# A change to a kernel

A Trainium2 kernel in Tile. Each change is traced through the code before it is run; then its result is given, and at the end why.

## The inputs

From the reference program:

~~~python
kernel_name = 'mk_adaln_d2_jaxref_r8_c41b63'
~~~

The reference program's inputs, by name, type and shape:

~~~text
L0_attn_x: float32 [8, 512, 128]
L0_attn_Wq: float32 [128, 128]
L0_attn_bq: float32 [128]
L0_attn_Aq: float32 [8, 128]
L0_attn_Bq: float32 [128, 8]
L0_attn_Wk: float32 [128, 128]
L0_attn_bk: float32 [128]
L0_attn_Ak: float32 [8, 128]
L0_attn_Bk: float32 [128, 8]
L0_attn_Wv: float32 [128, 128]
L0_attn_bv: float32 [128]
L0_attn_Av: float32 [8, 128]
L0_attn_Bv: float32 [128, 8]
L0_attn_Wo: float32 [128, 128]
L0_attn_bo: float32 [128]
L0_attn_Ao: float32 [8, 128]
L0_attn_Bo: float32 [128, 8]
L0_ffn_w_router: float32 [8, 128]
L0_ffn_W1: float32 [8, 512, 128]
L0_ffn_b1: float32 [8, 512]
L0_ffn_W2: float32 [8, 128, 512]
L0_ffn_b2: float32 [8, 128]
L0_ffn_Ws1: float32 [512, 128]
L0_ffn_bs1: float32 [512]
L0_ffn_Ws2: float32 [128, 512]
L0_ffn_bs2: float32 [128]
L0_c: float32 [8, 128]
L0_wmod: float32 [128, 768]
L1_attn_conv_w: float32 [128, 1, 4]
L1_attn_conv_b: float32 [128]
L1_attn_Win: float32 [128, 80]
L1_attn_b_in: float32 [80]
L1_attn_Wout: float32 [16, 128]
L1_attn_b_out: float32 [128]
L1_attn_A_log: float32 [16]
L1_ffn_dw_kernel: float32 [128, 1, 3]
L1_ffn_dw_bias: float32 [128]
L1_ffn_pw_w: float32 [128, 128]
L1_ffn_pw_b: float32 [128]
L1_ffn_router_w: float32 [8, 128]
L1_ffn_router_b: float32 [8]
L1_ffn_expert_w: float32 [8, 128, 128]
L1_ffn_expert_b: float32 [8, 128]
L1_ffn_out_w: float32 [128, 128]
L1_ffn_out_b: float32 [128]
L1_ffn_norm_w: float32 [128]
L1_ffn_ff_down_w: float32 [32, 128]
L1_ffn_ff_down_b: float32 [32]
L1_ffn_ff_up_w: float32 [128, 32]
L1_ffn_ff_up_b: float32 [128]
L1_c: float32 [8, 128]
L1_wmod: float32 [128, 768]
~~~

## The kernel

This version passes the check below. Parts that the changes do not touch are left out, as marked.

~~~python
import math
from contextlib import ExitStack
import concourse.bass as bass
import concourse.tile as tile
from concourse import mybir
from concourse.masks import make_identity
from concourse._compat import with_exitstack
from concourse.bass import IndirectOffsetOnAxis
FP = mybir.dt.float32
I32 = mybir.dt.int32
U32 = mybir.dt.uint32
AF = mybir.ActivationFunctionType
ALU = mybir.AluOpType
AX = mybir.AxisListType
PSUM = bass.MemoryType.PSUM
B, S, D = 8, 512, 128
P = 128
NC4 = S // P
NT = B * NC4
NE, NF = 8, 4
# ... lines 21 to 25 left out
BLK = 256
PB = (6, 2)
PC = tuple(n * NC4 for n in PB)
CAP = tuple(n * S for n in PB)
NBLK = tuple(2 * n * S // BLK + NE - 1 for n in PB)
def home(b):
    return (0, b) if b < PB[0] else (1, b - PB[0])
# ... lines 33 to 44 left out
        self.engine, self.pin = engine, pin
# ... lines 46 to 69 left out
):
    nc = tc.nc
    V, A, G, T, Q = nc.vector, nc.scalar, nc.gpsimd, nc.tensor, nc.sync
    const = ctx.enter_context(tc.tile_pool(name="const", bufs=1))
    stat = ctx.enter_context(tc.tile_pool(name="stat", bufs=4))
# ... lines 75 to 77 left out
        return const.tile(shape, FP, tag=name, name=name)
# ... lines 79 to 81 left out
    for b in range(B):
        xb = ct([P, NC4, D], f"x{b}")
        nc.sync.dma_start(out=xb, in_=x_in[b].rearrange("(c p) d -> p c d", p=P))
        xs.append(xb)
    ident = ct([P, P], "ident")
# ... lines 87 to 117 left out
    def col(name, i=0, n=1):
        a = COLS[name][0] + i
        return pc[:, a : a + n]
# ... lines 121 to 124 left out
    tri = ct([P, NE, NE], "tri")
# ... lines 126 to 128 left out
    ones = ct([P, P], "ones")
    V.memset(ones, 1.0)
    before = ct([P, P], "before")
# ... lines 132 to 158 left out
    ga_rows = ct([P, B, D], "ga_rows")
# ... lines 160 to 162 left out
    with tc.tile_pool(name="ps0", bufs=3, space=PSUM) as ps0:
# ... lines 164 to 217 left out
    def modulate(dst, pt, mod, ks, kc, b):
        A.activation(
# ... lines 220 to 222 left out
            bias=mod[:, ks, b : b + 1],
            scale=mod[:, kc, b : b + 1],
# ... lines 225 to 240 left out
    def ranks(p, pool, on):
        shape = [P, NC4, NE, NE]
        pj = p.unsqueeze(2).to_broadcast(shape)
        pe = p.unsqueeze(3).to_broadcast(shape)
        gt = pool.tile(shape, FP, tag="rk_gt", name="rk_gt", bufs=1)
        eq = pool.tile(shape, FP, tag="rk_eq", name="rk_eq", bufs=1)
        V.tensor_tensor(gt, pj, pe, ALU.is_gt)
        V.tensor_tensor(eq, pj, pe, ALU.is_equal)
        G.tensor_tensor(eq, eq, tri.unsqueeze(1).to_broadcast(shape), ALU.mult)
        on.tensor_tensor(gt, gt, eq, ALU.add)
        rk = pool.tile([P, NC4, NE], FP, tag="rk", name="rk")
        if on is V:
            V.tensor_reduce(rk, gt, AX.X, ALU.add)
        else:
            folded(rk, gt)
        return rk
    def bc8(t):
        return t.unsqueeze(2).to_broadcast([P, NC4, NE])
    def root_begin(r, var, eps, scale=None, on=None):
# ... lines 260 to 273 left out
    dram = ctx.enter_context(tc.tile_pool(name="rows", bufs=1, space=bass.MemoryType.DRAM))
    x_rows = [dram.tile([NE * CAP[h], D], FP, tag=f"x_rows{h}", name=f"x_rows{h}") for h in range(2)]
    y_rows = [dram.tile([NBLK[h] * BLK, D], FP, tag=f"y_rows{h}", name=f"y_rows{h}") for h in range(2)]
    g_rows = [dram.tile([NE, S], FP, tag=f"g_rows{b}", name=f"g_rows{b}") for b in range(B)]
# ... lines 278 to 287 left out
    pin = tc.keep_in_program_order
    V, A, G, Q = (InOrder(e, pin) for e in (V, A, G, Q))
# ... lines 290 to 292 left out
    with tc.tile_pool(name="at", bufs=2) as at, tc.tile_pool(name="sc", bufs=4, space=PSUM) as psc, tc.tile_pool(
        name="mx", bufs=2, space=PSUM
    ) as pmx:
# ... lines 296 to 303 left out
        def pair(name):
            return pmx.tile([P, 2, S], FP, tag="mx", name=name)
        def bank(name):
            return psc.tile([P, NC4, P], FP, tag="sc", name=name)
        def flat(ps):
            return ps.rearrange("p c t -> p (c t)")
# ... lines 310 to 340 left out
        def values(b):
            ht = batch[b]["ht"]
            ps = bank("pv")
# ... lines 344 to 385 left out
        def scores(t, half):
# ... lines 387 to 389 left out
            for i in range(2):
                j = 2 * half + i
                r = 32 * j
                ps = flat(bank("ps"))
                pin(
                    T.matmul(
                        ps, lhsT=kt[r : r + 32, kc * P : (kc + 1) * P], rhs=qt[r : r + 32, :], start=True, stop=True
# ... lines 397 to 405 left out
        def weigh(g, qc):
            b, m = g // 4, g % 4
            q = slice(P * qc, P * qc + P)
            ps = bank("av")
# ... lines 410 to 436 left out
        def channels_back(b):
# ... lines 438 to 443 left out
            wo = at.tile([P, D], FP, tag="wo", name="wo")
# ... lines 445 to 456 left out
        after = {}
# ... lines 458 to 496 left out
        def tokens(b, step):
# ... lines 498 to 504 left out
            elif step <= NC4:
# ... lines 506 to 508 left out
                A.activation(
# ... lines 510 to 512 left out
                    bias=chosen["nm"][:, c : c + 1],
                    scale=rs2[:, b * NC4 + c : b * NC4 + c + 1],
# ... lines 515 to 528 left out
        def route(b):
            h, j = home(b)
            hh, i4 = half[h], slice(NC4 * j, NC4 * j + NC4)
# ... lines 532 to 539 left out
        def choose(b, step):
            h, j = home(b)
            hh, i4 = half[h], slice(NC4 * j, NC4 * j + NC4)
# ... lines 543 to 549 left out
            elif step == 2:
                sm = stat.tile([P, NC4], FP, tag="sm4", name="sm4")
                V.tensor_reduce(sm, pr, AX.X, ALU.add)
                V.reciprocal(sm, sm)
                G.tensor_tensor(pr, pr, bc8(sm), ALU.mult)
            elif step == 3:
                chosen["rk"] = ranks(pr, fr, G)
            else:
                rk = chosen.pop("rk")
                sel = chosen[b] = fr.tile([P, NC4, NE], FP, tag="sel", name="sel")
                V.tensor_scalar(sel, rk, 2.0, None, ALU.is_lt)
                which = hh["which"][:, :, i4, :]
                for k in range(2):
                    V.tensor_scalar(which[:, k, :, :], rk, float(k), None, ALU.is_equal)
                G.tensor_tensor(hh["gate"][:, i4, 0:NE], sel, pr, ALU.mult)
                tmp = fr.tile([P, 2, NC4, NE], FP, tag="tmp", name="tmp")
                G.tensor_tensor(tmp, which, pr.unsqueeze(1).to_broadcast([P, 2, NC4, NE]), ALU.mult)
                folded(hh["gates"][:, :, i4], tmp)
        def place(b, step):
            h, j = home(b)
            hh, i4 = half[h], slice(NC4 * j, NC4 * j + NC4)
            if step == 0:
                sel = chosen[b]
                ps = bank("pcount")
                counts = [ps[:, k, 0 : NC4 * NE] for k in range(2)]
                for m, dst in zip((before, ones), counts):
                    pin(T.matmul(dst, lhsT=m, rhs=sel.rearrange("p c e -> p (c e)"), start=True, stop=True))
                cnt = fr.tile([P, 2, NC4 * NE], FP, tag="cnt", name="cnt")
                A.copy(cnt, ps[:, 0:2, 0 : NC4 * NE])
                chosen["cnt"] = cnt
            elif step == 1:
                cnt = chosen.pop("cnt")
                ahead, tot = (cnt[:, k, :].rearrange("p (c e) -> p e c", e=NE) for k in range(2))
                nxt = hh["next"]
# ... lines 584 to 587 left out
            else:
                inc = chosen.pop("inc")
                tmp = fr.tile([P, 2, NC4, NE], FP, tag="tmp", name="tmp")
                at_e = inc.rearrange("p e c -> p c e").unsqueeze(1).to_broadcast([P, 2, NC4, NE])
                G.tensor_tensor(tmp, hh["which"][:, :, i4, :], at_e, ALU.mult)
                folded(hh["xrows"][:, :, i4], tmp)
                ux = chosen["ux", b] = fr.tile([P, 2, NC4], U32, tag="ux", name="ux")
                G.tensor_copy(ux, hh["xrows"][:, :, i4])
        def scatter(b, n):
            h, _ = home(b)
# ... lines 598 to 608 left out
        def table(h, step):
            hh, n, j = half[h], NBLK[h], CAP[h] // BLK
            shape = [P, n, NE]
            def tt(m, name):
                return fr.tile([P, NBLK[0] * NE], FP, tag=name, name=name, bufs=1)[:, 0:m]
            if step == 0:
                own = stat.tile([P, NE], FP, tag="own", name="own")
                V.scalar_tensor_tensor(own, count[:, 0:NE], -float(CAP[h]), hh["next"], ALU.mult, ALU.add)
                cmp = tt(NE * j, "cmp").rearrange("p (e j) -> p e j", j=j)
                steps = stat.tile([P, CAP[0] // BLK], FP, tag="steps", name="steps")[:, 0:j]
                V.tensor_scalar(steps, count[:, 0:j], float(BLK), None, ALU.mult)
                V.tensor_tensor(
                    cmp,
                    own.unsqueeze(2).to_broadcast([P, NE, j]),
                    steps.unsqueeze(1).to_broadcast([P, NE, j]),
                    ALU.is_gt,
                )
                ends = stat.tile([P, NE], FP, tag="ends", name="ends")
                V.tensor_reduce(ends, cmp, AX.X, ALU.add)
                cmp = tt(NE * NE, "cmp").rearrange("p (e j) -> p e j", j=NE)
                V.tensor_tensor(cmp, ends.unsqueeze(1).to_broadcast([P, NE, NE]), tri, ALU.mult)
                ahead = stat.tile([P, NE], FP, tag="ahead", name="ahead")
                V.tensor_reduce(ahead, cmp, AX.X, ALU.add)
                V.tensor_tensor(ends, ends, ahead, ALU.add)
                V.tensor_scalar(ahead, ahead, float(BLK), None, ALU.mult)
                V.scalar_tensor_tensor(hh["shift"], count[:, 0:NE], -float(CAP[h]), ahead, ALU.mult, ALU.add)
                blocks["ends"] = ends
            elif step == 1:
                cmb = blocks["cmb"] = tt(n * NE, "cmb").rearrange("p (n e) -> p n e", e=NE)
                V.tensor_tensor(
                    cmb,
                    count[:, 0:n].unsqueeze(2).to_broadcast(shape),
                    blocks.pop("ends").unsqueeze(1).to_broadcast(shape),
# ... lines 642 to 644 left out
                V.tensor_reduce(of, cmb, AX.X, ALU.add)
                V.tensor_scalar(of, of, float(NE - 1), None, ALU.min)
                V.tensor_copy(hh["of"], of)
                V.tensor_tensor(
                    cmb, of.unsqueeze(2).to_broadcast(shape), count[:, 0:NE].unsqueeze(1).to_broadcast(shape), ALU.is_equal
                )
            elif step == 2:
                wide = tt(n * NE, "wide").rearrange("p (n e) -> p n e", e=NE)
                V.tensor_tensor(wide, blocks["cmb"], hh["shift"].unsqueeze(1).to_broadcast(shape), ALU.mult)
                row0 = tt(n, "of")
                V.tensor_reduce(row0, wide, AX.X, ALU.add)
                V.scalar_tensor_tensor(row0, count[:, 0:n], float(BLK), row0, ALU.mult, ALU.subtract)
                V.tensor_scalar(row0, row0, float(NE * CAP[h] - BLK), None, ALU.min)
                V.tensor_copy(hh["row0"], row0)
            else:
                f = step - 3
                wide = tt(n * NE, "wide").rearrange("p (n e) -> p n e", e=NE)
                b1 = col("b1", 0, NE * NF).rearrange("p (e f) -> p f e", f=NF)
                G.tensor_tensor(wide, blocks["cmb"], b1[:, f : f + 1, :].to_broadcast(shape), ALU.mult)
                folded(hh["bias"][:, :, f], wide)
        def rows_back(h):
            hh = half[h]
            shape = [P, 2, PC[h], NE]
            tmp = fr.tile([P, 2 * PC[0] * NE], FP, tag="tmph", name="tmph", bufs=1)[:, 0 : 2 * PC[h] * NE]
            tmp = tmp.rearrange("p (k c e) -> p k c e", k=2, e=NE)
            V.tensor_tensor(
                tmp, hh["which"], hh["shift"].unsqueeze(1).unsqueeze(1).to_broadcast(shape), ALU.mult
            )
            yr = stat.tile([P, 2, PC[0]], FP, tag="yr", name="yr", bufs=1)[:, :, 0 : PC[h]]
            V.tensor_reduce(yr, tmp, AX.X, ALU.add)
            V.tensor_tensor(hh["yrows"], yr, hh["xrows"], ALU.add)
        def fill(h, i, n):
            wide = x_rows[h].rearrange("(p r) d -> p (r d)", p=P).rearrange("p (k s) -> p k s", s=P)
            Q.dma_start(out=wide[:, i : i + n, :], in_=zeros.unsqueeze(1).to_broadcast([P, n, P]))
        fills = [(h, i) for h in range(2) for i in range(0, NE * CAP[h] * D // P // P, 16)]
        for k, (h, i) in enumerate(fills):
            at_slot(2 * k, lambda h=h, i=i: fill(h, i, 16))
        steps = [(tokens, i) for i in range(NC4 + 2)] + [(turn,), (route,)]
        steps += [(choose, i) for i in range(5)] + [(place, i) for i in range(3)] + [(scatter, i) for i in range(2 * NC4)]
        when_slot = (51, 54, 55, 56, 57, 58, 62, 64, 66, 68, 70, 72, 76, 78, 80, 82)
        when_slot += tuple(84 + 2 * i for i in range(2 * NC4))
        for b in range(B - 1):
            for (do, *args), s in zip(steps, when_slot):
                at_slot(32 * b + s, lambda do=do, b=b, args=args: do(b, *args))
        for i in range(TABLE):
            at_slot(32 * PB[0] + 52 + (4 * i if i < 3 else 2 * i + 6), lambda i=i: table(0, i))
        def slot(s):
# ... lines 692 to 698 left out
            for do in after.get(s, []):
                do()
# ... lines 701 to 703 left out
        def when(t, do, *args):
            events.setdefault(t, []).append(lambda: do(*args))
        def lt(shape, name, tag=None, bufs=1):
            return lw.tile(shape, FP, tag=tag or name, name=name, bufs=bufs)
        def b4(b):
            return slice(NC4 * b, NC4 * b + NC4)
        shared, turned = {}, {}
        def routed(h, i):
            def fetch(it):
                e, r = (
                    nc.values_load(
# ... lines 715 to 718 left out
                        skip_runtime_bounds_check_because="held to the last one by a minimum",
                    )
                    for name, most in (("of", NE - 1), ("row0", NE * CAP[h] - BLK))
# ... lines 722 to 724 left out
                Q.dma_start(out=it["xg"], in_=x_rows[h][bass.ds(r, BLK), :].rearrange("(c p) d -> p c d", p=P))
                it["w1"] = fr.tile([P, NF * P], FP, tag="w1b", name="w1b", bufs=3)
                Q.dma_start(out=it["w1"], in_=w1t[:, bass.ds(e, 1), :].rearrange("p o f -> p (o f)"))
            def fetch_2(it):
                it["w2"] = fr.tile([P, NF, D], FP, tag="w2b", name="w2b", bufs=3)
                Q.dma_start(
# ... lines 731 to 733 left out
            def turn_in(it):
                ps = bank("pxt")
                for c in range(2):
                    pin(T.transpose(ps[:, c, :], it["xg"][:, c, :], ident))
                it["x"] = fw.tile([P, BLK], FP, tag="xt", name="xt")
                V.tensor_copy(it["x"], flat(ps)[:, 0:BLK])
            def leave(it, py):
                yb = fw.tile([P, 2, D], FP, tag="yb", name="yb", bufs=3)
                A.copy(yb, py[:, 0:2, :])
                Q.dma_start(
                    out=y_rows[h][BLK * i : BLK * (i + 1), :].rearrange("(c p) d -> p c d", p=P), in_=yb
                )
            return {
# ... lines 747 to 751 left out
                "bias": lambda f: half[h]["bias"][:, i, f : f + 1],
            }
        def everyone(b, i):
            h, j = home(b)
            hh = half[h]
            def fetch(it):
                if i == 0:
                    turned[b] = fw.tile([P, S], FP, tag="hl", name="hl", bufs=3)
                    Q.dma_start(out=turned[b], in_=h_chan[b])
                it["w1"], it["w2"] = ws1, ws2
                it["x"] = turned[b][:, BLK * i : BLK * (i + 1)]
            def turn_in(it):
                pg = bank("pgt")
                c0 = NC4 * j + 2 * i
                for c in range(2):
                    pin(T.transpose(pg[0 : NE + 1, c, :], hh["gate"][:, c0 + c, :], ident))
                it["gt"] = fw.tile([NE + 1, BLK], FP, tag="gt", name="gt", bufs=3)
                V.tensor_copy(it["gt"], flat(pg)[0 : NE + 1, 0:BLK])
            def first(it, py):
                for c in range(2):
                    pin(
                        T.matmul(
                            py[:, c, :],
                            lhsT=it["gt"][:, c * P : (c + 1) * P],
                            rhs=b2_sb,
                            start=(c == 0),
                            stop=False,
                            skip_group_check=True,
                        )
                    )
            def leave(it, py):
                if i == 0:
                    shared[b] = lt([P, NC4, D], "sh", bufs=B)
                A.copy(shared[b][:, 2 * i : 2 * i + 2, :], py[:, 0:2, :])
            it = {
                "fetch": fetch,
                "fetch_2": lambda it: None,
                "turn_in": turn_in,
                "leave": leave,
                "bias": lambda f: col("bs1", f),
                "shared": True,
            }
            it["first"] = lambda py: first(it, py)
            return it
        def up(it):
            ph = pair("ph").rearrange("p a (b t) -> p (a b) t", t=BLK)
            for f in range(NF):
                pin(T.matmul(ph[:, f, :], lhsT=it["w1"][:, f * P : (f + 1) * P], rhs=it["x"], start=True, stop=True))
            it["hid"] = fw.tile([P, NF, BLK], FP, tag="hid", name="hid")
            for f in range(NF):
                A.activation(it["hid"][:, f, :], ph[:, f, :], AF.Gelu_apprx_tanh, bias=it["bias"](f))
        def down(it):
            py = bank("pyb")
# ... lines 805 to 819 left out
        def gather(b, n):
            c, k = n // 2, n % 2
            h, j = home(b)
            if n == 0:
                gathered[b] = lt([P, 2, NC4, D], "yg", bufs=3)
# ... lines 825 to 832 left out
        def combine(b):
            h, j = home(b)
            acc, yg = shared[b], gathered.pop(b)
# ... lines 836 to 841 left out
            V.tensor_tensor(acc, acc, sb_rows[:, b : b + 1, :].to_broadcast([P, NC4, D]), ALU.mult)
            V.tensor_tensor(xs[b], xs[b], acc, ALU.add)
            stats(xs[b], mv3, b)
        k1 = {}
        def row_tiles(src, dst):
            for b0 in range(0, B, 4):
                pg = bank("prow")
                for b in range(b0, b0 + 4):
                    pin(
                        T.matmul(
                            pg[:, b - b0, :], lhsT=src[:, b : b + 1].to_broadcast([P, P]), rhs=ident, start=True, stop=True
                        )
                    )
                A.copy(dst[b0 // 4], pg)
        def fours(rows):
            return [rows[:, b0 : b0 + 4, :] for b0 in range(0, B, 4)]
        def scaled_rows(k, c, dst):
            g = stat.tile([P, B], FP, tag="mag", name="gcol")
            V.tensor_scalar(g, mod1[:, k, :], col(c), None, ALU.mult)
            row_tiles(g, fours(dst))
        def norm_row():
            pg = bank("pnw")
            pin(T.matmul(pg[:, 0, :], lhsT=col("norm_w").to_broadcast([P, P]), rhs=ident, start=True, stop=True))
            k1["nw"] = lt([P, D], "nw")
            A.copy(k1["nw"], pg[:, 0, :])
        def states_1():
            rep = lt([16, 8, 16], "rep")
            V.tensor_copy(rep, ident[0:16, 0:16].unsqueeze(1).to_broadcast([16, 8, 16]))
            pr = flat(bank("prep"))
            pin(
                T.matmul(
                    pr[:, 0 : 6 + D], lhsT=rep.rearrange("n b m -> n (b m)"), rhs=ssm_sb, start=True, stop=True
                )
            )
            sr = k1["sr"] = lt([P, 6 + D], "sr")
            V.tensor_copy(sr, pr[:, 0 : 6 + D])
            hm = lt([P, 2], "hm")
            V.tensor_reduce(hm, ident.rearrange("p (s h n) -> p h s n", h=2, n=16), AX.XY, ALU.add)
# ... lines 880 to 889 stand in the diff
                c = slice(16 * h, 16 * h + 16)
                V.tensor_copy(wip[:, 0, h, c], win_sb[:, 0:16])
                for k in (1, 2):
                    two = win_sb[:, 32 * k - 16 : 32 * k + 16].rearrange("p (n two) -> p n two", two=2)
# ... lines 894 to 900 stand in the diff
            small = k1["small"] = lt([P, 1], "small")
            V.tensor_scalar(small, an, -A_EPS, None, ALU.is_gt)
            large = lt([P, 1], "large")
            V.tensor_scalar(large, small, -1.0, 1.0, ALU.mult, ALU.add)
            asm = k1["asm"] = lt([P, 1], "asm")
            V.tensor_mul(asm, an, small)
            inva = k1["inva"] = lt([P, 1], "inva")
# ... lines 908 to 925 stand in the diff
                V.tensor_scalar(pwk[:, t, :], l1w_sb[:, 0, :], col("dw_k", t), None, ALU.mult)
            pp = flat(bank("ppb"))
            pin(T.matmul(pp[:, 0:1], lhsT=l1w_sb[:, 0, :], rhs=col("dw_bias"), start=True, stop=True))
            pwb = k1["pwb"] = lt([P, 1], "pwb")
            V.tensor_add(pwb, pp[:, 0:1], col("pw_b"))
        held = {}
        def centre(b, mv, rs, v):
            r = rs[:, b4(b)]
            root_end(r, v)
            nm = stat.tile([P, NC4], FP, tag="nm", name="nm")
            V.scalar_tensor_tensor(nm, mv[:, b4(b), 0], -1.0, r, ALU.mult, ALU.mult)
            xh = lt([P, NC4, D], "xh", bufs=2)
            for c in range(NC4):
                A.activation(
                    xh[:, c, :], xs[b][:, c, :], AF.Identity, bias=nm[:, c : c + 1], scale=r[:, c : c + 1]
                )
            return xh
        def channels(b, xh, ks, kc, lead, tail):
            hq = lt([P, S + 2], "hq", bufs=3)
            if lead:
                G.memset(hq[:, 0:lead], 0.0)
            if tail:
                G.memset(hq[:, lead + S : lead + S + tail], 0.0)
            pt = bank("ptn")
            for c in range(NC4):
# ... lines 951 to 957 stand in the diff
            held["xh", b] = centre(b, mv3, rs3, held.pop(("v3", b)))
            G.tensor_tensor(xs[b], xs[b], gab_rows[:, b : b + 1, :].to_broadcast([P, NC4, D]), ALU.add)
        def ssm_channels(b):
            held["hp", b] = channels(b, held.pop(("xh", b)), 0, 1, 1, 1)
        def ssm_conv(b):
            hp, n = held.pop(("hp", b)), S - 1
            xc = lt([P, S], "xc", bufs=2)
            G.memset(xc[:, n:S], 0.0)
            V.tensor_scalar(xc[:, 0:n], hp[:, 0:n], col("conv_w", 0), col("conv_b"), ALU.mult, ALU.add)
            for k in range(1, 4):
                V.scalar_tensor_tensor(
                    xc[:, 0:n], hp[:, k : k + n], col("conv_w", k), xc[:, 0:n], ALU.mult, ALU.add
                )
            held["xc", b] = xc
# ... lines 972 to 1049 stand in the diff
                    T.matmul(
                        py[:, c, :], lhsT=held["ci"][r, c * P : (c + 1) * P], rhs=wo[r, :], start=True, stop=True
# ... lines 1052 to 1057 stand in the diff
            held["v4", b] = root_begin(rs4[:, b4(b)], mv4[:, b4(b), 1], 1e-5)
        def ffn_centre(b):
            held["xh", b] = centre(b, mv4, rs4, held.pop(("v4", b)))
            G.tensor_tensor(xs[b], xs[b], cb_rows[:, b : b + 1, :].to_broadcast([P, NC4, D]), ALU.add)
        def ffn_channels(b):
            held["hq", b] = channels(b, held.pop(("xh", b)), 3, 4, 2, 0)
        def ffn_pointwise(b):
            hq = held.pop(("hq", b))
            pw = flat(bank("pw"))
            for t in range(3):
                pin(T.matmul(pw, lhsT=k1["pwk"][:, t, :], rhs=hq[:, t : t + S], start=(t == 0), stop=(t == 2)))
            x1 = flat(lt([P, NC4, D], "x1", tag="sh", bufs=B))
            sl = lt([P, S], "sl", tag="xc", bufs=2)
            A.activation(sl, pw, AF.Silu, bias=k1["pwb"])
            G.tensor_tensor(x1, hq[:, 2 : S + 2], sl, ALU.add)
            x1s[b] = x1
        def ffn_logits(b):
            x1 = x1s[b]
            pl = bank("pl1")
            for c in range(NC4):
                pin(
                    T.matmul(
                        pl[:, c, 0:NE], lhsT=x1[:, c * P : (c + 1) * P], rhs=wrout_sb[:, 1, :], start=True, stop=True
                    )
                )
# ... lines 1083 to 1098 stand in the diff
        def ffn_gates_out(b):
            pg = flat(bank("pgt1"))
            for c in range(NC4):
                pin(T.transpose(pg[0:NE, c * P : (c + 1) * P], ffn[b]["gate"][:, c, :], ident))
# ... lines 1103 to 1121 stand in the diff
                pin(
                    T.matmul(
                        ffn[b]["r"][:, c, :],
                        lhsT=x[:, c * P : (c + 1) * P],
                        rhs=w,
                        start=(start and c == 0),
                        stop=stop,
                        skip_group_check=True,
                    )
                )
        def expert_in(b, e):
            pe = flat(bank("pe"))
            pin(T.matmul(pe, lhsT=l1w_sb[:, 2 + e, :], rhs=x1s[b], start=True, stop=True))
            ye = ek.tile([P, S], FP, tag="ye", name="ye", bufs=5)
            A.activation(ye, pe, AF.Silu, bias=col("eb", e))
# ... lines 1137 to 1151 stand in the diff
            f["ss"] = stat.tile([P, NC4], FP, tag="ss4", name="ss4")
            sq = ek.tile([P, D], FP, tag="sq", name="sq", bufs=1)
            for c in range(NC4):
                A.activation(sq, f["r"][:, c, :], AF.Square, accum_out=f["ss"][:, c : c + 1])
        def rms_root(b):
            f = ffn[b]
            f["rr"] = stat.tile([P, NC4], FP, tag="rr4", name="rr4")
            f["v"] = root_begin(f["rr"], f["ss"], 1e-6, 1.0 / D)
        def rms_scale(b):
            f = ffn[b]
            root_end(f["rr"], f["v"])
            h2 = f["h2"] = ek.tile([P, NC4, D], FP, tag="h2", name="h2", bufs=1)
            for c in range(NC4):
                V.scalar_tensor_tensor(h2[:, c, :], f["r"][:, c, :], f["rr"][:, c : c + 1], k1["nw"], ALU.mult, ALU.mult)
        def rms_turn(b):
            f = ffn[b]
            pt = bank("ph2")
            for c in range(NC4):
                pin(T.transpose(pt[:, c, :], f["h2"][:, c, :], ident))
            f["h2t"] = flat(lt([P, NC4, D], "h2t", tag="sh", bufs=B))
            A.copy(f["h2t"], flat(pt))
            f["diag"] = ek.tile([P, D], FP, tag="diag", name="diag", bufs=4)
            V.tensor_scalar(f["diag"], ident, mod1[:, 5, b : b + 1], None, ALU.mult)
            f["up"] = ek.tile([32, D], FP, tag="futg", name="futg", bufs=4)
            V.tensor_tensor(f["up"], fut_sb, mpads[b // 4][0:32, b % 4, :], ALU.mult)
        def ff_down(b):
            f = ffn[b]
            pf = flat(bank("pf"))
            pin(T.matmul(pf[0:32, :], lhsT=fdt_sb, rhs=f["h2t"], start=True, stop=True))
            f["ff"] = ek.tile([32, S], FP, tag="ff", name="ff", bufs=4)
            A.activation(f["ff"], pf[0:32, :], AF.Gelu, bias=fdb_sb)
        def ff_up(b):
            f = ffn[b]
            pu = bank("pu")
            for c in range(NC4):
                q = slice(c * P, (c + 1) * P)
                pin(
                    T.matmul(
                        pu[:, c, :], lhsT=f["h2t"][:, q], rhs=f["diag"], start=(c == 0), stop=False, skip_group_check=True
                    )
                )
            for c in range(NC4):
                q = slice(c * P, (c + 1) * P)
                pin(
                    T.matmul(
                        pu[:, c, :], lhsT=f["ff"][:, q], rhs=f["up"], start=False, stop=True, skip_group_check=True
                    )
                )
            V.tensor_add(xs[b], xs[b], pu)
            Q.dma_start(out=out[b].rearrange("(c p) d -> p c d", p=P), in_=xs[b])
        work = [routed(0, i) for i in range(NBLK[0])]
        work += [everyone(b, i) for b in range(B) for i in range(BLK // P)]
        work += [routed(1, i) for i in range(NBLK[1])]
        n = len(work)
        last = B - 1
        for (do, *args), t in zip(steps, (7, 9, 9, 10, 10, 11, 12, *range(13, 30))):
            when(t, do, last, *args)
        for i in range(TABLE):
            when(22 + i, table, 1, i)
        when(21, rows_back, 0)
        when(29, rows_back, 1)
        when(6, row_tiles, mod1[:, 2, :], fours(ga_rows))
        when(7, scaled_rows, 2, "b_out", gab_rows)
        when(13, row_tiles, mod0[:, 5, :], fours(sb_rows))
        when(14, scaled_rows, 5, "ff_up_b", cb_rows)
        when(10, row_tiles, mod1[:, 5, :], mpads[0:2])
        when(11, norm_row)
        when(23, states_1)
        when(26, states_2)
        when(28, pointwise)
# ... lines 1222 to 1273 stand in the diff
        LAST = 2 * STEPS + 8
        at_slot(LAST - 3, lambda: work[0]["fetch"](work[0]))
        at_slot(LAST - 2, lambda: (work[0]["fetch_2"](work[0]), work[1]["fetch"](work[1])))
        at_slot(LAST - 1, lambda: (work[1]["fetch_2"](work[1]), work[2]["fetch"](work[2])))
        for s in range(min(after), LAST):
            slot(s)
        ate_cm.__exit__(None, None, None)
        lw_cm = tc.tile_pool(name="lw", bufs=1, reuse_waits="tile")
        lw = lw_cm.__enter__()
        fw_cm = tc.tile_pool(name="fw", bufs=2, reuse_waits="tile")
        fw = fw_cm.__enter__()
        slots = iter(range(LAST, max(after) + 1))
        for i in range(-1, n + 1):
# ... lines 1287 to 1293 left out
            if 0 <= i + 1 < n:
                work[i + 1]["turn_in"](work[i + 1])
            if 0 <= i < n:
                up(work[i])
            if 0 <= i < n - 3:
                work[i + 3]["fetch"](work[i + 3])
            if i >= 1:
                down(work[i - 1])
            if 0 <= i < n - 2:
                work[i + 2]["fetch_2"](work[i + 2])
            if i < n:
                for do in events.pop(i, []):
                    do()
# ... lines 1307 to 1310 left out
        er_cm = tc.tile_pool(name="er", bufs=1, side="right", reuse_waits="tile")
        er = er_cm.__enter__()
        for t in sorted(events):
            for do in events[t]:
                do()
# ... lines 1316 to 1318 left out
def kernel(**inputs):
# ... lines 1320 to 1331 left out
    columns = {
        "bq": q("bq"), "bk": q("bk"), "bv": q("bv"), "bo": q("bo"), "bs2": f("bs2"), "conv_b": s("conv_b"),
# ... lines 1334 to 1336 left out
        "conv_w": s("conv_w").reshape(D, 4), "dw_k": g("dw_kernel").reshape(D, 3),
    }
    b_in = s("b_in")
    arrays = {
# ... lines 1341 to 1343 left out
        "lora": np.stack([q("A" + n) for n in "qkvo"] + [q("B" + n).T for n in "qkvo"], axis=1),
# ... lines 1345 to 1361 left out
    feeds, args = {}, []
    for name, v in arrays.items():
        v = np.ascontiguousarray(v)
        feeds[f"in_{name}"] = v
        args.append(nc.dram_tensor(f"in_{name}", v.shape, mybir.dt.from_np(v.dtype), kind="ExternalInput").ap())
    args.append(nc.dram_tensor("out_0", (B, S, D), FP, kind="ExternalOutput").ap())
    with tile.TileContext(nc) as tc:
        tile_adaln_two_blocks(tc, *args)
    r = run(nc, [feeds], core_ids=[0])
    return r.results[0]["out_0"]
~~~

## The check

Each version is built for the chip and then run in the instruction-level simulator with its race detector on. The run must end, and the outputs must be finite and agree with the reference within bounds. A version can fail by a data race, a semaphore race, a deadlock, NaN or inf, wrong values, a read of memory that it has not written, or a refusal by the build. The simulator fills memory that was never written with NaN and refuses most reads of bytes that still belong to an earlier tile. Tile gives a tile its slot at its first write; tiles of one tag take their slots in the order in which the code first writes them, while other ready work may be reordered; a deadlock over slots is found when the kernel is built.

## Change 1, to the kernel above

~~~diff
--- before.py
+++ after.py
@@ -880,10 +880,10 @@
             wop = k1["wop"] = lt([P, 2, D], "wop")
             for h in range(2):
                 V.tensor_scalar(wop[:, h, :], sr[:, 6:], hm[:, h : h + 1], None, ALU.mult)
-            bias = k1["bias"] = lt([P, 2, 3], "sbias")
-            V.tensor_copy(bias[:, 0, 0:1], sr[:, 1:2])
-            V.tensor_add(bias[:, 0, 1:3], sr[:, 2:5:2], sr[:, 3:6:2])
-            V.tensor_scalar(bias[:, 0, 1:3], bias[:, 0, 1:3], 0.5, None, ALU.mult)
+            bias = k1["bias"] = lt([P, 3], "sbias")
+            V.tensor_copy(bias[:, 0:1], sr[:, 1:2])
+            V.tensor_add(bias[:, 1:3], sr[:, 2:5:2], sr[:, 3:6:2])
+            V.tensor_scalar(bias[:, 1:3], bias[:, 1:3], 0.5, None, ALU.mult)
             wip = k1["wip"] = lt([P, 3, 2, 32], "wip")
             V.memset(wip, 0.0)
             for h in range(2):
@@ -894,7 +894,7 @@
                     V.tensor_add(wip[:, k, h, c], two[:, :, 0], two[:, :, 1])
                     V.tensor_scalar(wip[:, k, h, c], wip[:, k, h, c], 0.5, None, ALU.mult)
         def states_2():
-            sr, wip, bias = k1["sr"], k1["wip"], k1["bias"]
+            sr = k1["sr"]
             an = k1["an"] = lt([P, 1], "an")
             A.activation(an, sr[:, 0:1], AF.Exp)
             V.tensor_scalar(an, an, -1.0, None, ALU.mult)
@@ -908,18 +908,6 @@
             V.scalar_tensor_tensor(inva, an, large, small, ALU.mult, ALU.add)
             V.reciprocal(inva, inva)
             V.tensor_mul(inva, inva, large)
-            taps = k1["taps"] = lt([P, 4, 3, 2, 32], "taps")
-            for t in range(4):
-                V.tensor_scalar(taps[:, t, :, :, :], wip, col("conv_w", t), None, ALU.mult)
-            pb = flat(bank("pcb"))
-            for k in range(3):
-                for h in range(2):
-                    pin(
-                        T.matmul(
-                            pb[0:32, k : k + 1], lhsT=wip[:, k, h, :], rhs=col("conv_b"), start=(h == 0), stop=(h == 1)
-                        )
-                    )
-            V.tensor_add(bias[0:32, 1, :], bias[0:32, 0, :], pb[0:32, 0:3])
         def pointwise():
             pwk = k1["pwk"] = lt([P, 3, D], "pwk")
             for t in range(3):
@@ -951,7 +939,8 @@
                 pin(T.transpose(pt[:, c, :], xh[:, c, :], ident))
             modulate(hq[:, lead : lead + S], pt, mod1, ks, kc, b)
             return hq
-        PAIRS = (PB[0] // 2, PB[1] // 2)
+        GB = B // 2
+        GR = 32 * GB // 2
         def ssm_root(b):
             held["v3", b] = root_begin(rs3[:, b4(b)], mv3[:, b4(b), 1], 1e-5)
         def ssm_centre(b):
@@ -972,78 +961,66 @@
         def ssm_project(h, s):
             if s == 0:
                 for name in ("dl", "bi", "ci"):
-                    held[name] = lt([P, S], name)[0 : 32 * PAIRS[h], :]
-                    if h == 1:
-                        G.memset(held[name][:, S - 1 : S], 0.0)
-            steps, n = [], S
+                    held[name] = lt([GR, S], name)
+            ps = flat(bank("pj"))
             for i in range(2):
-                b = h * PB[0] + 2 * s + i
-                if h == 0:
-                    steps.append((k1["wip"][:, :, i, :], held.pop(("xc", b))))
-                else:
-                    n = S - 1
-                    hp = held.pop(("hp", b))
-                    steps += [(k1["taps"][:, t, :, i, :], hp[:, t : t + n]) for t in range(4)]
-            ps = flat(bank("pj"))
-            for t, (w, x) in enumerate(steps):
+                xc = held.pop(("xc", h * GB + 2 * s + i))
                 for k in range(3):
                     pin(
                         T.matmul(
-                            ps[32 * k : 32 * k + 32, 0:n],
-                            lhsT=w[:, k, :],
-                            rhs=x,
-                            start=(t == 0),
-                            stop=(t == len(steps) - 1),
+                            ps[32 * k : 32 * k + 32, :],
+                            lhsT=k1["wip"][:, k, i, :],
+                            rhs=xc,
+                            start=(i == 0),
+                            stop=(i == 1),
                         )
                     )
             for k, name in enumerate(("dl", "bi", "ci")):
-                A.copy(held[name][32 * s : 32 * s + 32, 0:n], ps[32 * k : 32 * k + 32, 0:n])
-        def both(h, do):
-            q = 32 * PAIRS[h]
-            if h == 0:
-                do(slice(0, S), k1["bias"][0:q, 0, :])
+                A.copy(held[name][32 * s : 32 * s + 32, :], ps[32 * k : 32 * k + 32, :])
+        def chained(name, tag=None):
+            held[name] = lt([GR, S], name, tag=tag)
+            return held[name]
+        def of_states(name, i=0):
+            return k1[name][0:GR, i : i + 1]
+        def chain_1(h, step):
+            dl = held["dl"]
+            if step == 0:
+                V.tensor_scalar(dl, dl, of_states("bias"), None, ALU.add)
+                u = chained("u")
+                V.scalar_tensor_tensor(u, dl, -1.0, dl, ALU.mult, ALU.min)
             else:
-                do(slice(0, S - 1), k1["bias"][0:q, 1, :])
-                do(slice(S - 1, S), k1["bias"][0:q, 0, :])
-        def chained(h, name):
-            held[name] = lt([P, S], name)[0 : 32 * PAIRS[h], :]
-            return held[name]
-        def of_states(h, name):
-            return k1[name][0 : 32 * PAIRS[h], :]
-        def chain_1(h):
-            dl = held["dl"]
-            both(h, lambda c, b: V.tensor_scalar(dl[:, c], dl[:, c], b[:, 0:1], None, ALU.add))
-            u = chained(h, "u")
-            V.scalar_tensor_tensor(u, dl, -1.0, dl, ALU.mult, ALU.min)
-            A.activation(u, u, AF.Exp)
-            A.activation(u, u, AF.Ln, bias=ones[0 : 32 * PAIRS[h], 0:1])
-        def chain_2(h):
+                u = held["u"]
+                A.activation(u, u, AF.Exp)
+                A.activation(u, u, AF.Ln, bias=ones[0:GR, 0:1])
+        def chain_2(h, step):
             dl, u = held["dl"], held["u"]
-            V.scalar_tensor_tensor(dl, dl, 0.0, u, ALU.max, ALU.add)
-            ab = chained(h, "ab")
-            A.activation(ab, dl, AF.Exp, scale=of_states(h, "an"))
-            da = chained(h, "da")
-            G.tensor_scalar(da, dl, of_states(h, "asm"), None, ALU.mult)
-            ts = chained(h, "ts")
-            G.tensor_scalar(ts, da, 1.0 / 6.0, 0.5, ALU.mult, ALU.add)
-            G.tensor_tensor(ts, ts, da, ALU.mult)
-            G.tensor_scalar(ts, ts, 1.0, of_states(h, "small"), ALU.add, ALU.mult)
+            if step == 0:
+                V.scalar_tensor_tensor(dl, dl, 0.0, u, ALU.max, ALU.add)
+                da = chained("da")
+                G.tensor_scalar(da, dl, of_states("asm"), None, ALU.mult)
+                ts = chained("ts")
+                G.tensor_scalar(ts, da, 1.0 / 6.0, 0.5, ALU.mult, ALU.add)
+                G.tensor_tensor(ts, ts, da, ALU.mult)
+                G.tensor_scalar(ts, ts, 1.0, of_states("small"), ALU.add, ALU.mult)
+            else:
+                A.activation(chained("ab"), dl, AF.Exp, scale=of_states("an"))
         def chain_3(h):
-            bs = chained(h, "bs")
-            V.tensor_scalar(bs, held["ab"], -1.0, of_states(h, "inva"), ALU.add, ALU.mult)
+            bs = chained("bs", "da")
+            V.tensor_scalar(bs, held["ab"], -1.0, of_states("inva"), ALU.add, ALU.mult)
             V.tensor_add(bs, bs, held["ts"])
-            bi = held["bi"]
-            both(h, lambda c, b: V.scalar_tensor_tensor(bs[:, c], bi[:, c], b[:, 1:2], bs[:, c], ALU.add, ALU.mult))
+            V.scalar_tensor_tensor(bs, held["bi"], of_states("bias", 1), bs, ALU.add, ALU.mult)
         def chain_4(h):
-            hh = held["u"]
+            hh, ci = held["u"], held["ci"]
             V.tensor_tensor_scan(hh, held["ab"], held["bs"], 0.0, ALU.mult, ALU.add)
-            ci = held["ci"]
-            both(h, lambda c, b: V.scalar_tensor_tensor(ci[:, c], ci[:, c], b[:, 2:3], hh[:, c], ALU.add, ALU.mult))
+            V.scalar_tensor_tensor(ci, ci, of_states("bias", 2), hh, ALU.add, ALU.mult)
+        def out_weights(h):
+            for b in range(h * GB, h * GB + GB):
+                r = slice(32 * (b % GB // 2), 32 * (b % GB // 2) + 32)
+                wo = held["wo", b] = lt([P, D], "wo1", bufs=GB)
+                G.tensor_tensor(wo[r, :], k1["wop"][r, b % 2, :], ga_rows[r, b, :], ALU.mult)
         def ssm_out(b):
-            h, j = home(b)
-            r = slice(32 * (j // 2), 32 * (j // 2) + 32)
-            wo = lt([P, D], "wo1", bufs=2)
-            V.tensor_tensor(wo[r, :], k1["wop"][r, j % 2, :], ga_rows[r, b, :], ALU.mult)
+            r = slice(32 * (b % GB // 2), 32 * (b % GB // 2) + 32)
+            wo = held.pop(("wo", b))
             py = bank("py1")
             for c in range(NC4):
                 pin(
@@ -1052,6 +1029,7 @@
                     )
                 )
             V.tensor_add(xs[b], xs[b], py)
+        def ssm_stats(b):
             stats(xs[b], mv4, b)
         x1s, ffn = {}, {}
         def ffn_root(b):
@@ -1083,16 +1061,31 @@
             lg = stat.tile([P, NC4, NE], FP, tag="prob", name="lg")
             V.tensor_tensor(lg, pl[:, :, 0:NE], rb_sb.unsqueeze(1).to_broadcast([P, NC4, NE]), ALU.add)
             ffn[b] = {"lg": lg}
-        def ffn_gates(b):
+        def ffn_ranks(b):
+            lg = ffn[b]["lg"]
+            shape = [P, NC4, NE, NE]
+            pj, pe = lg.unsqueeze(2).to_broadcast(shape), lg.unsqueeze(3).to_broadcast(shape)
+            gt = ffn[b]["gt"] = lw.tile(shape, FP, tag="rk_gt", name="rk_gt", bufs=2)
+            eq = ffn[b]["eq"] = lw.tile(shape, FP, tag="rk_eq", name="rk_eq", bufs=2)
+            V.tensor_tensor(eq, pj, pe, ALU.is_equal)
+            G.tensor_tensor(eq, eq, tri.unsqueeze(1).to_broadcast(shape), ALU.mult)
+            V.tensor_tensor(gt, pj, pe, ALU.is_gt)
+        def ffn_chosen(b):
             f = ffn[b]
-            lg = f["lg"]
-            rk = ranks(lg, lw, V)
-            z = stat.tile([P, NC4, NE], FP, tag="ex", name="z")
+            lg, gt = f["lg"], f.pop("gt")
+            V.tensor_tensor(gt, gt, f.pop("eq"), ALU.add)
+            rk = f["rk"] = lt([P, NC4, NE], "rk", bufs=4)
+            V.tensor_reduce(rk, gt, AX.X, ALU.add)
+            z = f["z"] = lt([P, NC4, NE], "z", bufs=4)
             V.scalar_tensor_tensor(z, rk, 2.0, lg, ALU.is_lt, ALU.mult)
             sm = stat.tile([P, NC4], FP, tag="sm4", name="sm4")
             V.tensor_reduce(sm, z, AX.X, ALU.add)
             V.scalar_tensor_tensor(z, lg, 2.0, bc8(sm), ALU.mult, ALU.subtract)
-            A.activation(z, z, AF.Tanh, scale=0.5)
+        def ffn_tanh(b):
+            A.activation(ffn[b]["z"], ffn[b]["z"], AF.Tanh, scale=0.5)
+        def ffn_gates(b):
+            f = ffn[b]
+            z, rk = f.pop("z"), f.pop("rk")
             V.tensor_scalar(z, z, 1.0, 0.5, ALU.add, ALU.mult)
             gate = f["gate"] = stat.tile([P, NC4, NE], FP, tag="gate1", name="gate1")
             V.scalar_tensor_tensor(gate, rk, 2.0, z, ALU.is_lt, ALU.mult)
@@ -1103,19 +1096,17 @@
             gt = lt([NE, S], "gt1", bufs=2)
             A.copy(gt, pg[0:NE, :])
             Q.dma_start(out=g_rows[b], in_=gt)
-        def ffn_spread(b):
-            ffn[b]["g"] = []
-            for i in range(0, NE, 2):
-                gb = er.tile([P, 2, S], FP, tag="gb", name="gb", bufs=5)
-                Q.dma_start(out=gb, in_=g_rows[b][i : i + 2, :].partition_broadcast(P))
-                ffn[b]["g"].append(gb)
-        def sums_on_pool(b):
-            return b >= 3
+        def ffn_spread(b, i):
+            g = ffn[b].setdefault("g", [])
+            gb = er.tile([P, 2, S], FP, tag="gb", name="gb", bufs=5)
+            Q.dma_start(out=gb, in_=g_rows[b][2 * i : 2 * i + 2, :].partition_broadcast(P))
+            g.append(gb)
+        def sums_before(b):
+            return b < B - 1
         def ffn_residual(b):
             f = ffn[b]
             xb = ek.tile([P, S], FP, tag="x1b", name="x1b", bufs=2)
             A.activation(xb, x1s[b], AF.Identity, bias=col("out_b"))
-            f["r"] = pair("r").rearrange("p a (c d) -> p (a c) d", d=D)[:, 0:NC4, :]
             f["xb"] = xb
         def add_up(b, x, w, start, stop):
             for c in range(NC4):
@@ -1137,15 +1128,22 @@
             ffn[b]["ye", e] = ye
         def expert_gate(b, e):
             f = ffn[b]
-            t = f["t", e] = er.tile([P, S], FP, tag="t", name="t", bufs=4)
+            t = f["t", e] = er.tile([P, S], FP, tag="t", name="t", bufs=5)
             V.tensor_tensor(t, f.pop(("ye", e)), f["g"][e // 2][:, e % 2, :], ALU.mult)
-            if e % 2 == 1 and sums_on_pool(b):
-                G.tensor_tensor(t, f.pop(("t", e - 1)), t, ALU.add)
+            if sums_before(b):
+                n = 1
+                while n < 4 and (e + 1) % (2 * n) == 0:
+                    G.tensor_tensor(t, f.pop(("t", e - n)), t, ALU.add)
+                    n *= 2
+        def all_eight(b):
+            V.tensor_tensor(ffn[b]["t", NE - 1], ffn[b].pop(("t", 3)), ffn[b]["t", NE - 1], ALU.add)
+        def sum_begin(b):
+            f = ffn[b]
+            f["r"] = pair("r").rearrange("p a (c d) -> p (a c) d", d=D)[:, 0:NC4, :]
+            add_up(b, f.pop("xb"), ident, True, False)
         def expert_sum(b, e):
             f = ffn[b]
-            if e == 0:
-                add_up(b, f.pop("xb"), ident, True, False)
-            if ("t", e) in f and (e % 2 == 1 or not sums_on_pool(b)):
+            if ("t", e) in f:
                 add_up(b, f.pop(("t", e)), l1w_sb[:, 1, :], False, e == NE - 1)
         def rms_squares(b):
             f = ffn[b]
@@ -1222,52 +1220,61 @@
         t0 = NBLK[0] + 1
         for k in range(2 * PC[0]):
             when(t0 + (3 * k) // 10, gather, k // 8, k % 8)
-        for b, t in enumerate((36, 38, 41, 43, 46, 48)):
-            when(t, combine, b)
-            when(t + 1, ssm_root, b)
-            when(t + 2, ssm_centre, b)
-            when(t + 3, ssm_channels, b)
-            when(t + 4, ssm_conv, b)
-            if b % 2:
-                when(t + 5, ssm_project, 0, b // 2)
-        for i, do in enumerate((chain_1, chain_2, chain_3, chain_4)):
-            when(54 + i, do, 0)
-        lead_in = (ffn_root, ffn_centre, ffn_channels, ffn_pointwise, ffn_logits, ffn_gates, ffn_gates_out)
-        for b in range(PB[0]):
-            t = 58 + b // 2
-            when(t, ssm_out, b)
-            for i, do in enumerate(lead_in):
-                when(t + 1 + i + (b // 2 if i > 3 else 0), do, b)
+        normal = (combine, ssm_root, ssm_centre, ssm_channels, ssm_conv)
+        lead_in = (
+            ssm_out, ssm_stats, ffn_root, ffn_centre, ffn_channels, ffn_pointwise, ffn_logits, ffn_ranks, ffn_chosen,
+            ffn_tanh, ffn_gates, ffn_gates_out,
+        )
+        when_long, when_short = (0, 0, 1, 2, 3, 4, 5, 6, 7, 7, 8, 9), (0, 1, 2, 3, 4, 5, 7, 8, 9, 10, 11, 12)
+        def chain(h, t, every):
+            for i, (do, *args) in enumerate(((chain_1, 0), (chain_1, 1), (chain_2, 0), (chain_2, 1), (chain_3,), (chain_4,))):
+                when(t + every * i, do, h, *args)
+        for b, t in enumerate((36, 38, 40, 42, 45, 47)):
+            for i, do in enumerate(normal):
+                when(t + i, do, b)
+        when(44, ssm_project, 0, 0)
+        when(47, ssm_project, 0, 1)
+        when(40, out_weights, 0)
+        chain(0, 48, 1)
+        when(56, ssm_project, 1, 0)
+        for b in range(GB):
+            for i, do in zip(when_long, lead_in):
+                when(54 + b // 2 + i, do, b)
         for k in range(2 * PC[1]):
-            when(n + 1 + k, gather, PB[0] + k // 8, k % 8)
-        for b, t in ((6, n + 11), (7, n + 20)):
-            when(t, combine, b)
-            when(t + 1, ssm_root, b)
-            when(t + 2, ssm_centre, b)
-            when(t + 4, ssm_channels, b)
-        when(n + 27, ssm_project, 1, 0)
-        for i, do in enumerate((chain_1, chain_2, chain_3, chain_4)):
-            when(n + 28 + 2 * i, do, 1)
-        for b in range(PB[0], B):
-            t = n + 36 + 2 * (b - PB[0])
-            when(t, ssm_out, b)
-            for i, do in enumerate(lead_in):
-                when(t + 1 + i, do, b)
-        base = [n + 3 + NE * b for b in range(B)]
+            when(n + 1 + k // 2, gather, PB[0] + k // 8, k % 8)
+        for b, t in ((6, n + 6), (7, n + 10)):
+            for i, do in enumerate(normal):
+                when(t + i, do, b)
+        when(n + 5, out_weights, 1)
+        when(n + 16, ssm_project, 1, 1)
+        chain(1, n + 17, 1)
+        for b in range(GB, B):
+            for i, do in zip(when_short, lead_in):
+                when(n + 23 + (0, 1, 5, 9)[b - GB] + i, do, b)
+        base = [n + 2 + NE * b for b in range(B)]
         for b in range(B):
             t = base[b]
-            when(max(t - 3, n + 3), ffn_spread, b)
+            for i in range(NE // 2):
+                when(max(t - 3 + 2 * i, n + 2), ffn_spread, b, i)
+            when(t - 1, ffn_residual, b)
             for e in range(NE):
-                if e == 0:
-                    when(t, ffn_residual, b)
                 when(t + e, expert_in, b, e)
-                when(t + e + 2, expert_gate, b, e)
-                when(t + e + 4, expert_sum, b, e)
-            when(t + 12, rms_squares, b)
-            when(t + 13, rms_root, b)
-            when(t + 14, rms_scale, b)
-            when(t + 16, rms_turn, b)
-        for bs, t in ((range(4), base[3] + 18), (range(4, 7), base[6] + 17), ((7,), base[7] + 17)):
+                when(t + e + 3, expert_gate, b, e)
+            if sums_before(b):
+                when(t + 12, all_eight, b)
+                when(t + 14, sum_begin, b)
+                when(t + 14, expert_sum, b, NE - 1)
+                late = 15
+            else:
+                when(t + 2, sum_begin, b)
+                for e in range(NE):
+                    when(t + e + 4, expert_sum, b, e)
+                late = 12
+            when(t + late, rms_squares, b)
+            when(t + late + 1, rms_root, b)
+            when(t + late + 2, rms_scale, b)
+            when(t + late + 4, rms_turn, b)
+        for bs, t in ((range(4), base[3] + 20), (range(4, 7), base[6] + 20), ((7,), base[7] + 18)):
             for b in bs:
                 when(t, ff_down, b)
                 when(t + 1 + (b - bs[0]), ff_up, b)
~~~

### Trace

1. Hunks in order. (a) `states_1`: `sbias` shrinks from `[P, 2, 3]` to `[P, 3]`. (b) `states_2`: `taps`, the `pcb` bank and the second bias row go. (c) `PAIRS` becomes `GB = B // 2 = 4` and `GR = 32 * 4 // 2 = 64`. (d) `ssm_project` and the chains: groups of four, `bs` under tag `da`; new `out_weights` with tag `wo1`, `bufs=4`. (e) `ssm_stats` is split from `ssm_out`. (f) The gates become `ffn_ranks`, `ffn_chosen`, `ffn_tanh` and `ffn_gates`, with tags `rk_gt`, `rk_eq` (2) and `rk`, `z` (4). (g) `ffn_spread(b, i)` issues one `gb` per call. (h) Expert sums move to a tree on GpSimd, with `t` at `bufs=5`, `all_eight` and `sum_begin`. (i) The schedule of `when` calls after the first gather loop is rewritten.

2. Constants. `NBLK[0] = 2*6*512//256 + 7 = 31` and `NBLK[1] = 8 + 7 = 15`. `work` has 31 + 16 + 15 = 62 items, so `n = 62`. Events below `n` run through `events.pop(i, [])`; the others run in `for t in sorted(events)`. Within one time, the order is that of registration.

3. Bias and weights. `bias[:, 0:1]` is copied, and `bias[:, 1:3]` is added and then halved, all in `states_1` at 23. `of_states("bias", i)` reads `[0:64, i:i+1]` for i = 0, 1, 2. Every column has its writer. `taps` and bias row 1 have no reader left among the printed lines.

4. `ssm_project(0, 0)`: b = 0, 1, with `lhsT=k1["wip"][:, k, i, :]`. The output `ps[32 * k : 32 * k + 32, :]` starts at partition 0, 32 or 64. Does the second k's `start` clear the first's bits? The Trainium skill's PSUM page says that the clearing covers only the bank in the quadrants written, and these quadrants are distinct. Each gets a start at i = 0 and an add at i = 1. The copy goes to rows `32 * s`, s = 0 or 1, inside 64 rows.

5. Tag `xc`, two slots. Convolutions fall at 36+4 = 40, 42, 44, 46, 49, 51; projects at 44, 47, 56. At 44, `ssm_conv(2)` is registered ahead of `ssm_project(0, 0)`, so xc2's memset is written in the code before the readers of xc0. Is that a cycle? The memset waits for xc0; xc0's last readers are PE matmuls that read xc0 and xc1, already written, and need a `pj` bank whose earlier tenants are read by earlier code. `centre(3)` lies between them but holds no matmul. Nothing the matmuls need sits behind the memset, provided that ordering is per engine; the body of `keep_in_program_order` is left out. The earlier `gb` schedule likewise wrote a tile before the reader that freed its slot, since four tiles of the next batch were asked for with two still to be read. No cycle is shown. `conv(4)` at 49 follows the project at 47, and `sl` of `ffn_pointwise` at 58 follows the project at 56.

6. Chains. Is `da` read after `bs` takes its tag's only slot? `ts` is computed from `da` in `chain_2` step 0, and `chain_3` comes later; `bs` first waits for those reads. `u` is reused as `hh` and fully overwritten by the scan. Group 1 reallocates `dl` only at `ssm_project(1, 0)`, 56, after `chain_4(0)` at 53, but `ci` of group 0 is read by `ssm_out` at 54 and 55. `ssm_out(2)` and `(3)` at 54+1 = 55 precede 56. That closes.

7. `out_weights(0)` at 40 writes `wo[r, :]` for b = 0..3 from `wop` (23) and `ga_rows` (6), in SBUF with equal partitions, so GpSimd may do it. `out_weights(1)` at n+5 = 67 needs the slots freed by the outputs at 54 and 55. `ssm_out` reads only `wo[r, :]`.

8. Expert tree. e = 1 adds t0; e = 3 adds t2, then t1; e = 5 and 7 repeat this, and `all_eight` adds t3 into t7. At t+14 `expert_sum(b, 7)` finds key 7 and closes with `stop=True`. For b = 7 `sum_begin` at t+2 comes before the first sum at t+4. The `("t", e)` keys are consistent.

9. `gb`, five slots. Tile (b+1, i) follows five tiles after (b, i-1), last read at t+2i+2; its own spread is at t+5+2i. No pressure there.

10. What does `ffn_spread` read, and who wrote it? The line is `Q.dma_start(out=gb, in_=g_rows[b][2 * i : 2 * i + 2, :]...)`. The only printed writer is `Q.dma_start(out=g_rows[b], in_=gt)` in `ffn_gates_out`. For b = 0: gates out at 54+9 = 63 = n+1; spreads at max(n-1+2i, n+2) = n+2, n+2, n+3, n+5. Written first. For b = 3: gates out at 55+9 = 64 = n+2, spread from n+23. Written first.

11. b = 4, the first of the second group. `for b in range(GB, B)` with `(0, 1, 5, 9)[0] = 0` and `when_short` gives: `ssm_out` n+23, `ffn_pointwise` n+28, `ffn_logits` n+30, `ffn_ranks` n+31, `ffn_chosen` n+32, `ffn_tanh` n+33, `ffn_gates` n+34, `ffn_gates_out` n+35. `base[4] = n + 2 + 32 = n+34`, so the spreads fall at n+31, n+33, n+35 and n+37. The dictionary `ffn[4]` exists from n+30, so Python raises nothing. Spreads i = 0 and i = 1 are thus emitted before the write of n+35; i = 2 is registered after it in the same time, and i = 3 is later.

12. Could anything else make those rows valid? `g_rows4` is its own tag in the DRAM pool with `bufs=1`, and no other printed line writes it. Dependencies follow the code's order, so the write becomes a write after a read and is held behind the two spreads; no reordering can put it first. The gate values at n+31 do not even exist yet, since `gate` is made at n+34. Rows 0 to 3 of `g_rows[4]` are read unwritten.

13. Remaining batches: b = 5 gates out n+36, spread n+39; b = 6 n+40 against n+47; b = 7 n+44 against n+55. Only b = 4 is short. The old schedule had b = 4 in its first lead-in, well before its spread at n+32.

14. Tag `sh`, eight slots: at n+37 the x1 tiles of batches 0 to 3 are past their `expert_in` reads (n+9, n+17, n+25, n+33), so x1 of 4 to 7 and three `h2t` tiles fit.

15. Weighing. The read of `g_rows[4]` ahead of its only write is certain on every schedule. It would also give NaN in `expert_gate(4, 0)`, but the unwritten read comes first; a builder refusal of a read from a tile without a slot is less likely. The `xc` ordering of step 5 is only a possibility. The forecast is failure by a read of memory never written.

Verdict before the run: it reads memory that it has not written, or goes out of bounds (chance of passing: 4 in 100).

### Result

The version produced NaN or inf.

~~~text
NonfiniteError: g_rows4_281 has 131072 nan elements, 100%
~~~

## Trying a fix

Steps 10 to 12 found this. The message's `g_rows4` is the table of b = 4, and 131072 = 128 * 2 * 512 elements is one `ffn_spread` broadcast, issued at n+31 or n+33, ahead of `ffn_gates_out` at n+35. Clamping the second group's spreads to n+35 suffices.

~~~diff
--- before.py
+++ after.py
@@ -1256,5 +1256,5 @@
             t = base[b]
             for i in range(NE // 2):
-                when(max(t - 3 + 2 * i, n + 2), ffn_spread, b, i)
+                when(max(t - 3 + 2 * i, n + 35 if b >= GB else n + 2), ffn_spread, b, i)
             when(t - 1, ffn_residual, b)
             for e in range(NE):
~~~

The spreads of b = 4 now fall at n+35, n+35, n+35 and n+37; at n+35 `ffn_gates_out` is registered first, so the write precedes all of them. The first gate use stays at n+37. At n+35 only the last `gb` of b = 3 still has a read to come, so four of five slots are live. Batches 5 to 7 keep their times. A fault hidden behind the NaN, such as a wrong late sum, remains possible. Chance of passing: 88 in 100.

The patched version passed the check.

The run confirms that ordering the spreads of b = 4 behind `ffn_gates_out` is enough; the patched version was not run on a chip. The patch cures the fault. It gives up lead: the first two spreads move from n+31 and n+33 to n+35, beside the third, ahead of gate uses at n+37 and n+39. Another place is the lead-in's start at n+23: it would have to come by n+19, so that `ffn_gates_out` falls by n+31, and `chain_4` would have to come by n+19 as well, not at n+22.

## Why change 1 failed

Dependencies follow the order in which the code issues the accesses. A write issued after a read of the same rows can only be held behind that read; it never supplies its data.

Before the change, b = 4 was in the first lead-in: `ffn_gates_out` fell at 58 + 2 + 1 + 6 + 2 = 69, which is n+7, and the spread at n+32.

A chip would be harmed too (not run): the gate products of experts 0 to 3 in batch 4 would use whatever DRAM held.

The trace in hindsight. The forecast of failure and its cause were right, though the check classed the result as NaN or inf and not as an unwritten read. Steps 10 to 12 decided it and hold. The message names the DRAM tile itself, as step 15 expected when it put that read ahead of `expert_gate(4, 0)`. Step 5 rested partly on the left-out body of `keep_in_program_order`; its `xc` order stands unchanged in the patched version, which passed, with `ssm_conv(2)` and `ssm_project(0, 0)` both at 44, so that doubt is closed. The failing run also built, so no slot deadlock was found there.

To carry over. When a change reschedules producers and consumers of a tile by computed times, compute the write time and first read time for every batch, above all the first batch of a late group, and where the two are equal, check which is registered first.
